# A change to a kernel

A Trainium2 kernel in raw Bass. Each change is traced through the code before it is run; then its result is given, and at the end why.

## The kernel

This version passes the check below. Parts that the changes do not touch are left out, as marked.

~~~python
import numpy as np
import concourse.bass as bass
from concourse import mybir
F32 = mybir.dt.float32
F32R = mybir.dt.float32r
BF16 = mybir.dt.bfloat16
F16 = mybir.dt.float16
I32 = mybir.dt.int32
U32 = mybir.dt.uint32
ALU = mybir.AluOpType
ACT = mybir.ActivationFunctionType
AX = mybir.AxisListType
NTOK, D, HID, NEXP = 2048, 128, 512, 8
NB, SEQ, NHEAD = 8, 256, 16
NPAIR, NONE = 16, 7
NT = 2 * NPAIR + NONE
NTP = 40
KINDS = "PPPPSPPSPPSPPSPPSPPSPPS"
NS = len(KINDS)
SLOTS, PLACE = [], []
for kind in KINDS:
    n, ones = len(PLACE), KINDS[:len(SLOTS)].count("S")
# ... lines 23 to 28 left out
W_N = 1160
STEPS = 4
RING = (0, 1, 2, 4, 5)
GN = 14
C_ID, C_MASK, C_BLK, C_CEN = 0, 128, 256, 384
C_TAB = 512
C_P = 1536
C_IT = 1537
C_K = 1577
C_L = 1593
C_SP = 1657
C_SR = 1680
C_W = 1703
C_T = 1711
C_B = 1727
C_CM = 1731
C_N = 1859
B_IO, B_TRI, B_ONE = 0, 128, 256
B_N = 384
W_Q, W_K, W_V, W_O, W_QS, W_KS, W_E, W_G = 0, 128, 256, 384, 512, 640, 768, 776
W_A = 778
def constants():
    c = np.zeros((128, C_N), np.float32)
    p = np.arange(128)
    c[:, C_ID:C_ID + 128] = np.eye(128)
    c[:, C_MASK:C_MASK + 128] = p[None, :] >= p[:, None]
    same = (p[:, None] // 8) == (p[None, :] // 8)
    c[:, C_BLK:C_BLK + 128] = same
    c[:, C_CEN:C_CEN + 128] = np.eye(128) - same / 8.0
    ex = np.arange(0, 8, 2, dtype=np.float32) / np.float32(8)
    angle = np.power(np.float32(10.0), np.float32(-4.0) * ex).astype(np.float32)
    pos = np.arange(SEQ, dtype=np.float32)
    ang = (pos[None, :] * angle[(p % 8) // 2][:, None]).astype(np.float32).astype(np.float64)
    sgn = np.where(p % 2 == 0, -1.0, 1.0)[:, None]
    g = (1.0 - 2.0 ** (-5.0 - (p // 8)))[:, None]
    up, down = g ** pos[None, :], g ** -pos[None, :].astype(np.float64)
    for n, t in enumerate((np.cos(ang) * up, np.cos(ang) * down, np.sin(ang) * sgn * up, np.sin(ang) * sgn * down)):
        c[:, C_TAB + 256 * n:C_TAB + 256 * (n + 1)] = t
    c[:, C_P] = p
    c[:, C_IT:C_IT + NTP] = np.arange(NTP)
    ends = np.array([PLACE[ts[-1]] for ts in SLOTS])
    c[:, C_SP:C_SP + NS] = ends
    c[:, C_SR:C_SR + NS] = NT - 1 - ends
    c[:, C_K:C_K + 16] = 128 * np.arange(16)
    e = np.arange(8)
    c[:, C_L:C_L + 64] = (e[None, :] < e[:, None]).reshape(1, 64)
    c[:, C_T:C_T + 16] = 128 * np.arange(16)[None, :] + p[:, None] + 1
    c[:, C_W:C_W + 8] = 8 - e[None, :]
    c[:, C_CM:C_CM + 128] = np.eye(128) - 1.0 / 128
    c[:, C_B:C_B + 4] = (p[:, None] // 8) % 4 == np.arange(4)[None, :]
    b = np.zeros((128, B_N), np.float32)
    b[:, B_IO:B_IO + 128] = p[None, :]
    b[:, B_TRI:B_TRI + 128] = p[:, None] < p[None, :]
    b[:, B_ONE:B_ONE + 128] = 1
    return c, b
def moe_retention_kernel(nc, x, wts, wa, w2, cf, cb, out):
    def at(name, cols, dt, off, parts=128):
        return nc.alloc_sbuf_tensor_at(name, [parts, cols], dt, offset=off)
    room, place = [16512], {}
    def sb(name, cols, dt=F32):
        place[name] = room[0]
        t_ = at(name, cols, dt, room[0])
        room[0] += (cols * (2 if dt in (BF16, F16) else 4) + 31) // 32 * 32
        assert room[0] <= 229368, name
        return t_
# ... lines 94 to 104 left out
    ys = [sb(f"ys{i}", 128) for i in range(8)]
    ident = sb("ident", 128)
    gidx, sidx = sb("gidx", NTP, U32), sb("sidx", NTP, U32)
    ex, exi = sb("ex", NS), sb("exi", NS, I32)
    cs, tab, wt = sb("cs", 384), sb("tab", 1024), sb("wt", W_A)
    small, cbs = sb("small", C_CM - C_P), sb("cbs", B_N, F16)
    vsb = sb("vsb", 2048)
    qk, qs = sb("qk", 4096), sb("qs", 4096)
# ... lines 113 to 118 left out
    mv, st, rstd, nb, eps = sb("mv", 32), sb("st", 96), sb("rstd", 16), sb("nb", 16), sb("eps", 2)
    xn = at("xn", 2048, F32, place["w2l2"])
    cbf = at("cbf", B_N, F32, place["w2l1"])
    xrt = at("xrt", 2048, F32, place["w2h0"])
    cen = at("cen", 128, F32, place["w2h1"])
    xnt = at("xnt", 2048, F32, place["h1l0"])
    oh = [at(f"oh{i}", 1024, F16, place["h1h0"] + 2048 * i) for i in range(4)]
    bt = at("bt", 32 * NTP, F16, place["h20"])
    o = [place["h20"] + 2560]
    def scratch(name, cols, dt=F32):
        t_ = at(name, cols, dt, o[0])
        o[0] += (cols * (2 if dt in (BF16, F16) else 4) + 31) // 32 * 32
        return t_
    prod = scratch("prod", 256)
    past = scratch("past", 7 * NS)
    assert o[0] <= place["g2"]
    o[0] = place["g1"]
    sc, s0, s1, eq, cm = (scratch(n, 128) for n in ("sc", "s0", "s1", "eq", "cm"))
    pick = scratch("pick", 256)
    assert o[0] <= place["h1h0"]
    o[0] = place["g2"]
    mx = scratch("mx", 16)
    msk = scratch("msk", 128, F16)
    ce, po, pc, thr, lim, far = (scratch(n, c) for n, c in (("ce", 8), ("po", 16), ("pc", 16), ("thr", 8), ("lim", 8),
                                                            ("far", 8)))
    dst, dsi, dhi, dlo = scratch("dst", 32), scratch("dsi", 32, I32), scratch("dhi", 32, I32), scratch("dlo", 32, I32)
    dtf, dpf = scratch("dtf", 32), scratch("dpf", 32)
    tbg, exb, sel = scratch("tbg", NTP), scratch("exb", NS), scratch("sel", NS)
    tbe = scratch("tbe", NTP)
    assert o[0] <= place["ys0"]
    ps = [nc.alloc_psum_tensor(f"ps{i}", [128, 512], F32) for i in range(8)]
    xnd = nc.dram_tensor("xnd", (NTOK, D), F32, kind="Internal").ap()
    cmask, cblk, ccen = (cs[:, 128 * i:128 * i + 128] for i in range(3))
    pcol = small[:, C_P - C_P:C_P - C_P + 1]
    iot = small[:, C_IT - C_P:C_IT - C_P + NTP]
    end = small[:, C_SP - C_P:C_SP - C_P + NS]
    back_end = small[:, C_SR - C_P:C_SR - C_P + NS]
    k128 = small[:, C_K - C_P:C_K - C_P + 16]
    lm8 = small[:, C_L - C_P:C_L - C_P + 64]
    tok = small[:, C_T - C_P:C_T - C_P + 16]
    wgt = small[:, C_W - C_P:C_W - C_P + 8]
    own = small[:, C_B - C_P:C_B - C_P + 4]
    b_io, b_tri, b_one = (cbs[:, 128 * i:128 * i + 128] for i in range(3))
    S = nc.alloc_semaphore
    V, A, G, T, P = nc.vector, nc.scalar, nc.gpsimd, nc.tensor, nc.sync
    r3 = lambda ap, a, b: ap.rearrange("p (a b) -> p a b", a=a, b=b)
    mm = lambda o_, l, r, s=True, p=True: T.matmul(o_, l, r, start=s, stop=p, skip_group_check=True)
    d_x, d_g, d_w2, d_wa = ([S(f"d_{n}{i}") for i in range(k)] for n, k in
                            (("x", 4), ("g", 8), ("w2", 3), ("wa", 5)))
    d_small, d_id, d_we, d_cen, d_wt, d_tab, d_cs, d_cb, d_xn, d_out, d_s = (
        S(f"d_{n}") for n in ("small", "id", "we", "cen", "wt", "tab", "cs", "cb", "xn", "out", "s"))
    v_eps, v_ec, v_bn, v_mv, v_rs, v_nb, v_xn, v_cb, v_disp, v_bt, v_oh = (
        S(f"v_{n}") for n in ("eps", "ec", "bn", "mv", "rs", "nb", "xn", "cb", "disp", "bt", "oh"))
    v_t, v_rot, v_p, v_smt, v_gn, v_rn = (S(f"v_{n}") for n in ("t", "rot", "p", "smt", "gn", "rn"))
    v_h1l, v_w2h, v_w2l, v_ys = (S(f"v_{n}") for n in ("h1l", "w2h", "w2l", "ys"))
    a_sd, a_xn, a_ev, a_qx, a_kt, a_vm, a_rt, a_sq, a_an, a_y = (
        S(f"a_{n}") for n in ("sd", "xn", "ev", "qx", "kt", "vm", "rt", "sq", "an", "y"))
# ... lines 176 to 191 left out
    TWO = [i for i in range(NS) if len(SLOTS[i]) == 2 or i in (4, 7, 10, 13)]
    steps_of = {i: [2 * TWO.index(i) + 1, 2 * TWO.index(i) + 2] if i in TWO else [] for i in range(NS)}
    parts = lambda i: (steps_of[i][:1], steps_of[i][1:]) if len(SLOTS[i]) == 2 else (steps_of[i],)
    def scored(f):
        b, k = divmod(f, STEPS)
        return [("sc", 8 * b + 2 * k + g) for g in range(4)] if b < NB and k in (0, 2) else []
# ... lines 198 to 209 left out
    def emptied(u):
        kind, t = u
        if kind == "sc":
            return ev_sem(t)
        if kind == "xt":
            return a_xf, t + 1
        if kind == "l1":
            return a_g1, t + 1
        return a_h2, t + 1
    UNITS = [("r", 0), ("r", 1), ("r", 2), ("r", 3), ("x", 0), ("q", 0), ("qs", 0), ("x", 1), ("k", 0), ("ks", 0),
             ("v", 0), ("x", 2), ("q", 1), ("qs", 1), ("k", 1), ("ks", 1), ("v", 1), ("x", 3), ("q", 2), ("qs", 2),
             ("k", 2), ("ks", 2), ("v", 2), ("q", 3), ("qs", 3), ("k", 3), ("ks", 3), ("v", 3)]
    unit = {u: n for n, u in enumerate(UNITS)}
    UBANK = (0, 1, 2, 4, 5, 6, 7)
    ubank = lambda u: ps[UBANK[unit[u] % 7]]
# ... lines 225 to 234 left out
        n = 16 * len(SLOTS[u[1]]) if u[0] == "s" else 16
        added[u] = (total, total + n)
        total += n
    D_MSK, D_DST, D_EXP, D_IDX, D_ALL = 12, 33, 43, 45, 47
    def sync():
        def load_small(i):
            e = nc.sync.value_load(exi[0:1, i:i + 1], min_val=0, max_val=NEXP - 1)
            if i >= 5:
                P.wait_ge(v_ys, last(i - 5) + 1)
            P.dma_start(r3(was[i % 5][:], 4, W_N // 4),
                        wa[bass.ds(e, 1)].rearrange("e p (c k) -> (e p) c k", c=4)).then_inc(d_wa[i % 5], 16)
        def load_second(i):
            e = nc.sync.value_load(exi[0:1, i:i + 1], min_val=0, max_val=NEXP - 1)
            if i >= 3:
                P.wait_ge(t_l2, last(i - 3) + 1)
            P.dma_start(r3(raw[i % 3][:], 4, 512),
                        w2[bass.ds(e, 1)].rearrange("e (c p) k -> p (e c) k", p=128)).then_inc(d_w2[i % 3], 16)
        for i in range(4):
            P.dma_start(xv[:, 4 * i:4 * i + 4, :], xt[:, 4 * i:4 * i + 4, :]).then_inc(d_x[i], 16)
        P.dma_start(small[:], cf[:, C_P:C_CM]).then_inc(d_small, 16)
        P.dma_start(cbf[:], cb).then_inc(d_cb, 16)
        P.dma_start(wt[:, 0:W_E], wts[:, 0:W_E]).then_inc(d_wt, 16)
        P.dma_start(tab[:], cf[:, C_TAB:C_TAB + 1024]).then_inc(d_tab, 16)
        P.dma_start(cs[:], cf[:, 128:512]).then_inc(d_cs, 16)
        P.wait_ge(v_xn, 2)
        P.wait_ge(a_xn, 14)
        P.dma_start(xnd.rearrange("(t p) d -> p t d", p=128), xv).then_inc(d_xn, 16)
        P.dma_start(out, x).then_inc(d_out, 16)
        P.wait_ge(v_disp, D_EXP)
        load_small(0)
        load_second(0)
        load_small(1)
        for t in SLOTS[0]:
            P.wait_ge(d_g[t], 16)
        P.wait_ge(v_cb, 1)
        load_second(1)
        load_small(2)
        P.wait_ge(d_xn, 16)
        P.wait_ge(a_ev, unit["x", 3] + 1)
        load_second(2)
        for i in range(NS - 3):
            load_small(i + 3)
            load_second(i + 3)
    def scalar():
        def sqrt_x(h):
            A.wait_ge(v_mv, 2 * h + 2)
            A.activation(rstd[:, 8 * h:8 * h + 8], mvv[:, 8 * h:8 * h + 8, 1], ACT.Sqrt, bias=eps[:, 0:1]).then_inc(a_sd, 1)
        def norm_x(t):
            if t in (1, 8):
                A.wait_ge(v_nb, t // 8 + 1)
            if t % 4 == 0 or t == 1:
                A.wait_ge(t_u, unit["r", t // 4] + 1)
            c = slice(128 * t, 128 * t + 128)
            A.activation(xn[:, c], xn[:, c], ACT.Identity, bias=nb[:, t:t + 1], scale=rstd[:, t:t + 1]).then_inc(a_xn, 1)
        def empty(u):
            kind, j = u
            A.wait_ge(t_u, unit[u] + 1)
            if kind in ("r", "x", "v"):
                A.copy({"r": xrt, "x": xnt, "v": vsb}[kind][:, 512 * j:512 * j + 512], ubank(u)[:]).then_inc(a_ev, 1)
            else:
                held = (qk if len(kind) == 1 else qs)[:, 1024 * j:1024 * j + 1024]
                n = 0 if kind[0] == "q" else 256
                A.copy(r3(held, 2, 512)[:, :, n:n + 256], r3(ubank(u)[:], 2, 256)).then_inc(a_ev, 1)
        def spread_q(b):
            A.wait_ge(v_rot, b + 1)
            if b >= 2:
                A.wait_ge(t_qk, 8 * (b - 1))
            for m in range(4):
                e = A.activation(r3(qx[b % 2][:], 2, 512)[:, :, 128 * m:128 * m + 128],
                                 r3(qk[:, 512 * b:512 * b + 256], 2, 128), ACT.Copy, scale=own[:, m:m + 1])
            e.then_inc(a_qx, 1)
        def half_b3(i):
            A.wait_ge(d_wa[i % 5], 16 * (i // 5 + 1))
            b3 = was[i % 5][:, W_B3:W_B3 + 128]
            A.activation(b3, b3, ACT.Copy, scale=0.5).then_inc(a_b3, 1)
        def unpack_v(b):
            if b:
                A.wait_ge(t_av, 8 * b)
            else:
                A.wait_ge(g_vz, 2)
                A.wait_ge(a_ev, all_units)
            for c in range(2):
                e = A.copy(vm[c][:].rearrange("p (g m u) -> p g m u", g=4, m=4)[:, :, :, 0:8],
                           vsb[:, 256 * b + 128 * c:256 * b + 128 * c + 128].rearrange("p (g m u) -> p g m u", g=4, m=4))
            e.then_inc(a_vm, 1)
        def copy_kt(b):
            A.wait_ge(t_kt, b + 1)
            if b:
                A.wait_ge(t_s, b)
            A.copy(kt[:], ps[7][:, 256:384]).then_inc(a_kt, 1)
        def copy_rt(b):
            A.wait_ge(t_av, 8 * b + 8)
            if b + 1 < NB:
                A.wait_ge(t_kt, b + 2)
            if b:
                A.wait_ge(t_cen, b)
            A.copy(rt[:], ps[7][:, 0:256]).then_inc(a_rt, 1)
        def square(b):
            A.wait_ge(t_cen, b + 1)
            if b:
                A.wait_ge(t_y, b)
            A.activation(sq[:], ps[6][:, 0:256], ACT.Square).then_inc(a_sq, 1)
        def affine(b):
            A.wait_ge(t_back, b + 1)
            A.activation(sq[:], ps[6][:, 256:512], ACT.Identity, bias=wt[:, W_G + 1:W_G + 2], scale=wt[:, W_G:W_G + 1]).then_inc(a_an, 1)
        def copy_y(b):
            A.wait_ge(t_y, b + 1)
            if b:
                A.wait_ge(d_s, added["y", b - 1][1])
            A.copy(ob[:], ps[6][:, 0:256]).then_inc(a_y, 1)
        def step(f):
            b, k = divmod(f, STEPS)
            before, here = 1 <= b <= NB, b < NB
            if k == 0:
                if before:
                    copy_rt(b - 1)
                if here:
                    copy_kt(b)
                    unpack_v(b)
            if k == 1 and before:
                square(b - 1)
            if k == 3 and before:
                affine(b - 1)
            if k == 0 and 2 <= b < NB + 2:
                copy_y(b - 2)
            if k == 3 and b + 1 < NB:
                spread_q(b + 1)
        def w2_high(i):
            A.wait_ge(d_w2[i % 3], 16 * (i // 3 + 1))
            if i >= 3:
                A.wait_ge(t_l2, last(i - 3) + 1)
            A.copy(w2h[i % 3][:], raw[i % 3][:]).then_inc(a_w2h, 1)
        def copy_xf(i):
            n = wid(i)
            A.wait_ge(t_gT, last(i) + 1)
            if i >= 2:
                A.wait_ge(t_l1, last(i - 2) + 1)
            A.copy(xf[i % 2][:, 0:n], ring(("xt", i))[:, 0:n]).then_inc(a_xf, 1)
# ... lines 373 to 389 left out
        def h1_high(t):
            i = slot_of[t]
            cols = slice(512 * (t - first(i)), 512 * (t - first(i)) + 512)
            A.wait_ge(a_g1, t + 1)
            if i >= 2:
                A.wait_ge(t_l2, last(i - 2) + 1)
            A.copy(h1h[i % 2][:, cols], g1[:, cols]).then_inc(a_h1h, 1)
        def gelu2(t):
            i = slot_of[t]
# ... lines 399 to 408 left out
            e.then_inc(a_h2, 1)
        A.dma_start(ident[:], cf[:, 0:128]).then_inc(d_id, 16)
        A.dma_start(wt[:, W_E:W_A], wts[:, W_E:W_A]).then_inc(d_we, 16)
        A.dma_start(cen[:], cf[:, C_CM:C_N]).then_inc(d_cen, 16)
        A.wait_ge(v_eps, 1)
        A.activation(eps[:, 1:2], eps[:, 0:1], ACT.Sqrt)
# ... lines 415 to 421 left out
        sqrt_x(1)
        for t in range(4, 8):
            norm_x(t)
        empty(("x", 0))
        for t in range(8, 12):
            norm_x(t)
        for u in (("q", 0), ("qs", 0), ("x", 1)):
            empty(u)
        for t in range(12, 16):
            norm_x(t)
        A.activation(eps[:, 1:2], eps[:, 0:1], ACT.Gelu)
        for u in UNITS[8:]:
            empty(u)
        spread_q(0)
# ... lines 436 to 460 left out
    def vector():
        disp = [0]
        def dstep(ins):
            disp[0] += 1
            ins.then_inc(v_disp, 1)
        def chained():
            V.wait_ge(v_disp, disp[0])
# ... lines 468 to 472 left out
        def best(k):
# ... lines 474 to 482 left out
            dstep(V.tensor_tensor(eqv, pd3 if k == 0 else scv, per_t(mx[:]), ALU.is_equal))
            V.wait_ge(d_small, 16)
            chained()
            dstep(V.tensor_tensor(eqv, eqv, per_e(wgt), ALU.mult))
# ... lines 487 to 490 left out
        def chosen():
            chained()
            dstep(V.tensor_tensor(msk[:], pick[:, 0:128], pick[:, 128:256], ALU.add))
# ... lines 494 to 507 left out
            chained()
            dstep(V.tensor_reduce(pc[:], r3(cm[:], 16, 8), AX.X, ALU.add))
        def expert_of_slot():
            dstep(V.tensor_scalar(thr[:], pc[:, 0:8], 2.0, None, ALU.mult))
            chained()
            dstep(V.tensor_tensor(r3(past[:], NS, 7), end.unsqueeze(2).to_broadcast([128, NS, 7]),
                                  thr[:, 1:8].unsqueeze(1).to_broadcast([128, NS, 7]), ALU.is_ge))
            chained()
            dstep(V.tensor_reduce(ex[:], r3(past[:], NS, 7), AX.X, ALU.add))
            chained()
            dstep(V.tensor_tensor(r3(past[:], NS, 7), back_end.unsqueeze(2).to_broadcast([128, NS, 7]),
                                  pc[:, 9:16].unsqueeze(1).to_broadcast([128, NS, 7]), ALU.is_ge))
            chained()
            dstep(V.tensor_reduce(exb[:], r3(past[:], NS, 7), AX.X, ALU.add))
            dstep(V.scalar_tensor_tensor(mx[:, 0:1], po[:, 7:8], 2.0, thr[:, 7:8], ALU.mult, ALU.add))
            chained()
            dstep(V.tensor_tensor(sel[:], end, mx[:, 0:1].to_broadcast([128, NS]), ALU.is_lt))
            dstep(V.tensor_tensor(ex[:], ex[:], exb[:], ALU.subtract))
            chained()
            dstep(V.tensor_tensor(ex[:], ex[:], sel[:], ALU.mult))
            chained()
            dstep(V.tensor_tensor(exi[:], ex[:], exb[:], ALU.add))
        def slots_of_tokens():
            chained()
            dstep(V.tensor_tensor(far[:], pc[:, 0:8], po[:, 0:8], ALU.add))
            chained()
            dstep(V.scalar_tensor_tensor(far[:], far[:], 2.0, pc[:, 8:16], ALU.mult, ALU.add))
            dstep(V.tensor_scalar(lim[:], po[:, 0:8], 256.0, None, ALU.mult))
            chained()
            dstep(V.tensor_scalar(far[:], far[:], -128.0, 128.0 * (NT - 1), ALU.mult, ALU.add))
            dstep(V.tensor_tensor(s1v, r3(psd[:, 0:128], 16, 8), per_e(lim[:]), ALU.is_ge))
            chained()
            dstep(V.tensor_tensor(s1v, s1v, per_e(far[:]), ALU.mult))
            dstep(V.scalar_tensor_tensor(s0v, per_e(pc[:, 0:8]), 256.0, r3(psd[:, 0:128], 16, 8), ALU.mult, ALU.add))
            chained()
            dstep(V.tensor_tensor(s0[:], s0[:], s1[:], ALU.add))
            chained()
            dstep(V.tensor_tensor(r3(prod[:], 2, 128), r3(pick[:], 2, 128),
                                  s0[:].unsqueeze(1).to_broadcast([128, 2, 128]), ALU.mult))
            chained()
            dstep(V.tensor_reduce(dst[:], r3(prod[:], 32, 8), AX.X, ALU.add))
            chained()
            dstep(V.tensor_copy(dsi[:], dst[:]))
            chained()
            dstep(V.tensor_scalar(dhi[:], dsi[:], 7, None, ALU.logical_shift_right))
            dstep(V.tensor_scalar(dlo[:], dsi[:], 127, None, ALU.bitwise_and))
            chained()
            dstep(V.tensor_copy(dtf[:], dhi[:]))
            dstep(V.tensor_copy(dpf[:], dlo[:]))
        def tile_rows(j):
            bt3 = r3(bt[:, 16 * NTP * j:16 * NTP * (j + 1)], 16, NTP)
            if j == 0:
                V.wait_ge(v_disp, D_DST)
            V.tensor_tensor(bt3, iot.unsqueeze(1).to_broadcast([128, 16, NTP]),
                            dtf[:, 16 * j:16 * j + 16].unsqueeze(2).to_broadcast([128, 16, NTP]),
                            ALU.is_equal).then_inc(v_bt, 1)
            V.wait_ge(v_bt, 2 * j + 1)
            V.tensor_tensor(bt3, bt3, tok.unsqueeze(2).to_broadcast([128, 16, NTP]), ALU.mult).then_inc(v_bt, 1)
        def one_hots(q):
            V.wait_ge(v_disp, D_DST)
            V.tensor_tensor(r3(oh[q][:], 8, 128), b_io.unsqueeze(1).to_broadcast([128, 8, 128]),
                            dpf[:, 8 * q:8 * q + 8].unsqueeze(2).to_broadcast([128, 8, 128]),
                            ALU.is_equal).then_inc(v_oh, 1)
        def index_lists():
            V.wait_ge(t_tb, 1)
            dstep(V.tensor_scalar(tbg[:], psd[:, 0:NTP], -1.0, 0.0, ALU.add, ALU.max))
            chained()
            dstep(V.tensor_copy(gidx[:], tbg[:]))
            dstep(V.tensor_scalar(tbe[:], psd[:, 0:NTP], 0.0, 4096.0, ALU.is_equal, ALU.mult))
            chained()
            dstep(V.tensor_tensor(sidx[:], tbe[:], tbg[:], ALU.add))
        def stats(g):
            V.wait_ge(d_x[g], 16)
            for t in range(4 * g, 4 * g + 4):
                e = V.bn_stats(st[:, 6 * t:6 * t + 6], xn[:, 128 * t:128 * t + 128])
            e.then_inc(v_bn, 1)
            V.wait_ge(v_bn, g + 1)
            for t in range(4 * g, 4 * g + 4):
                e = V.bn_aggr(mv[:, 2 * t:2 * t + 2], st[:, 6 * t:6 * t + 6])
            e.then_inc(v_mv, 1)
        def scales(h):
            hs = slice(8 * h, 8 * h + 8)
            V.wait_ge(a_sd, h + 1)
            V.reciprocal(rstd[:, hs], rstd[:, hs]).then_inc(v_rs, 1)
            V.wait_ge(v_rs, h + 1)
            V.scalar_tensor_tensor(nb[:, hs], mvv[:, hs, 0], -1.0, rstd[:, hs], ALU.mult, ALU.mult).then_inc(v_nb, 1)
        def norm_x(t):
            V.wait_ge(t_u, unit["r", t // 4] + 1)
            c = slice(128 * t, 128 * t + 128)
            V.tensor_scalar(xn[:, c], xn[:, c], mv[:, 2 * t:2 * t + 1], rstd[:, t:t + 1], ALU.subtract,
                            ALU.mult).then_inc(v_xn, 1)
        def rotate(b):
            w = slice(512 * b, 512 * b + 512)
            V.wait_ge(a_ev, unit["ks", b // 2] + 1)
            V.wait_ge(d_tab, 16)
            V.tensor_tensor(qk[:, w], qk[:, w], tab[:, 0:512], ALU.mult).then_inc(v_t, 1)
            V.tensor_tensor(qs[:, w], qs[:, w], tab[:, 512:1024], ALU.mult).then_inc(v_t, 1)
            V.wait_ge(v_t, 2 * b + 2)
            V.tensor_tensor(qk[:, w], qk[:, w], qs[:, w], ALU.add).then_inc(v_rot, 1)
        def evac(n):
            V.wait_ge(t_qk, n + 1)
            if n >= 4:
                V.wait_ge(t_av, n - 3)
            V.wait_ge(d_cs, 16)
            V.tensor_tensor(r3(pt[n % 4][:], 4, 128), r3(ring(("sc", n))[:], 4, 128),
                            cmask.unsqueeze(1).to_broadcast([128, 4, 128]), ALU.mult).then_inc(v_p, 1)
        def mask_s(b):
            V.wait_ge(t_s, b + 1)
            if b:
                V.wait_ge(t_cross, b)
            V.tensor_tensor(smt[:], ps[7][:, 384:512], cblk, ALU.mult).then_inc(v_smt, 1)
        def norm(b):
            V.wait_ge(a_sq, b + 1)
            if b:
                V.wait_ge(v_rn, b)
            V.tensor_reduce(vr[:], r3(sq[:], 32, 8), AX.X, ALU.add).then_inc(v_gn, 1)
            V.wait_ge(v_gn, GN * b + 1)
            V.tensor_scalar(hv[:], vr[:], -0.0625, -0.5e-5, ALU.mult, ALU.add).then_inc(v_gn, 1)
            V.tensor_scalar(vr[:], vr[:], 0.125, 1e-5, ALU.mult, ALU.add).then_inc(v_gn, 1)
            V.wait_ge(v_gn, GN * b + 3)
            V.tensor_scalar(tn[:].bitcast(I32), vr[:].bitcast(I32), 1, None, ALU.logical_shift_right).then_inc(v_gn, 1)
            V.wait_ge(v_gn, GN * b + 4)
            V.tensor_scalar(yn[:].bitcast(I32), tn[:].bitcast(I32), -1, 1597463007, ALU.mult, ALU.add).then_inc(v_gn, 1)
# ... lines 631 to 642 left out
        def step(f):
            b, k = divmod(f, STEPS)
            if k == 1 and b < NB:
                mask_s(b)
            if k in (0, 2) and b < NB:
                for n in range(8 * b + 2 * k, 8 * b + 2 * k + 4):
                    evac(n)
            if k == 1 and b + 1 < NB:
                rotate(b + 1)
            if k == 2 and 1 <= b <= NB:
                norm(b - 1)
        def h1_low(t):
            i = slot_of[t]
            cols = slice(512 * (t - first(i)), 512 * (t - first(i)) + 512)
            V.wait_ge(a_h1h, 2 * pairs_to[i] - 1 + t - first(i))
            if i >= 2:
                V.wait_ge(t_l2, last(i - 2) + 1)
            V.tensor_tensor(h1l[i % 2][:, cols], g1[:, cols], h1h[i % 2][:, cols], ALU.subtract).then_inc(v_h1l, 1)
        def w2_low(i, half):
            cols = slice(1024 * half, 1024 * half + 1024)
            if i:
                V.wait_ge(a_w2h, pairs_to[i] - 1)
            else:
                V.wait_ge(v_w2h, 1)
            V.tensor_tensor(w2l[i % 3][:, cols], raw[i % 3][:, cols], w2h[i % 3][:, cols].bitcast(F32),
                            ALU.subtract).then_inc(v_w2l, 1)
        def w2_high_first():
            V.wait_ge(d_w2[0], 16)
            V.tensor_copy(w2h[0][:], raw[0][:]).then_inc(v_w2h, 1)
        def out3(t):
            i = slot_of[t]
            V.wait_ge(t_l3, last(i) + 1)
            if t >= 8:
                V.wait_ge(d_s, added["s", slot_of[t - 8]][1])
            half = 128 * (t - first(i))
            V.wait_ge(a_b3, i + 1)
            V.scalar_tensor_tensor(ys[t % 8][:], ps[3][:, half:half + 128], 0.5, was[i % 5][:, W_B3:W_B3 + 128], ALU.mult,
                                   ALU.add).then_inc(v_ys, 1)
        V.memset(eps[:], 1e-5).then_inc(v_eps, 1)
        stats(0)
        V.wait_ge(t_ec, 1)
# ... lines 684 to 690 left out
        scales(1)
        V.wait_ge(d_cb, 16)
        V.tensor_copy(cbs[:], cbf[:]).then_inc(v_cb, 1)
        best(0)
# ... lines 695 to 697 left out
        slots_of_tokens()
        expert_of_slot()
        tile_rows(0)
        one_hots(0)
        one_hots(1)
        tile_rows(1)
        one_hots(2)
        one_hots(3)
        index_lists()
        rotate(0)
        w2_high_first()
# ... lines 709 to 733 left out
        def gather(t):
            if t >= 8:
                G.wait_ge(t_gT, t - 7)
            c = PLACE[t]
            G.indirect_dma_start(xg[t % 8][:], None, xnd,
                                 bass.IndirectOffsetOnAxis(ap=gidx[:, c:c + 1], axis=0)).then_inc(d_g[t % 8], 16)
        def scatter(i):
            for t in SLOTS[i]:
                c = PLACE[t]
                G.wait_ge(v_ys, t + 1)
                if added["s", i][0]:
                    G.wait_ge(d_s, added["s", i][0])
                else:
                    G.wait_ge(d_out, 16)
                G.indirect_dma_start(out, bass.IndirectOffsetOnAxis(ap=sidx[:, c:c + 1], axis=0), ys[t % 8][:], None,
                                     bounds_check=NTOK - 1, oob_is_err=False, compute_op=ALU.add).then_inc(d_s, 16)
        def add_y(b):
            G.wait_ge(a_y, b + 1)
            if added["y", b][0]:
                G.wait_ge(d_s, added["y", b][0])
            else:
                G.wait_ge(d_out, 16)
            G.dma_start(ov[b], ob[:].rearrange("p (c d) -> p c d", c=2), accum_op=ALU.add).then_inc(d_s, 16)
        def step(f):
            b, k = divmod(f, STEPS)
            if k == 0 and 2 <= b < NB + 2:
                add_y(b - 2)
# ... lines 761 to 780 left out
    def tensor():
        def empty_bank(u):
            if unit[u] >= 7:
                T.wait_ge(a_ev, unit[u] - 6)
            return ubank(u)
        def keep_running(n):
            mm(ps[7][:, 0:n], vm[0][:, 0:128], vm[0][:, 0:n])
        def centre_experts():
            T.wait_ge(d_we, 16)
            T.wait_ge(d_cen, 16)
            mm(ps[7][:, 0:8], cen[:], wt[:, W_E:W_E + 8]).then_inc(t_ec, 1)
        def transpose_raw(g):
            if g == 0:
                T.wait_ge(d_id, 16)
            bank = empty_bank(("r", g))
            T.wait_ge(d_x[g], 16)
            for t in range(4 * g, 4 * g + 4):
                e = T.transpose(bank[:, 128 * (t % 4):128 * (t % 4) + 128], xn[:, 128 * t:128 * t + 128], ident[:])
            e.then_inc(t_u, 1)
        def transpose_x(g):
            bank = empty_bank(("x", g))
            if g == 0:
                T.wait_ge(v_xn, 2)
            T.wait_ge(a_xn, 4 * g + 2)
            for t in range(4 * g, 4 * g + 4):
                e = T.transpose(bank[:, 128 * (t % 4):128 * (t % 4) + 128], xn[:, 128 * t:128 * t + 128], ident[:])
            e.then_inc(t_u, 1)
        def expert_scores(g):
            T.wait_ge(a_ev, unit["r", g] + 1)
            if g == 0:
                T.wait_ge(v_ec, 1)
            for t in range(4 * g, 4 * g + 4):
                e = mm(psd[:, 8 * t:8 * t + 8], xrt[:, 128 * t:128 * t + 128], ec[:])
            if g == 3:
                e.then_inc(t_sc, 1)
        def project(kind, j):
            bank = empty_bank((kind, j))
            T.wait_ge(a_ev, unit["x", j] + 1)
            if kind == "q" and j == 0:
                T.wait_ge(d_wt, 16)
            w = {"q": W_Q, "qs": W_QS, "k": W_K, "ks": W_KS}[kind]
            mm(bank[:], wt[:, w:w + 128], xnt[:, 512 * j:512 * j + 512]).then_inc(t_u, 1)
        def project_v(j):
            bank = empty_bank(("v", j))
            for k in range(4):
                e = mm(bank[:, 128 * k:128 * k + 128], xnt[:, 512 * j + 128 * k:512 * j + 128 * k + 128],
                       wt[:, W_V:W_V + 128])
            e.then_inc(t_u, 1)
        def count_slots():
            mv3 = r3(msk[:], 16, 8)
            T.wait_ge(v_disp, D_MSK)
            T.wait_ge(v_cb, 1)
            mm(psd[:, 0:128], b_tri, msk[:], True, False)
            for t in range(16):
                e = mm(r3(psd[:, 8 * (t + 1):136], 16 - t, 8), b_one, mv3[:, t:t + 1, :].to_broadcast([128, 16 - t, 8]),
                       False, t == 15)
            e.then_inc(t_cnt, 1)
        def place_tokens(q):
            T.wait_ge(v_bt, 2 if q < 2 else 4)
            T.wait_ge(v_oh, q + 1)
            for i in range(8 * q, 8 * q + 8):
                e = mm(psd[:, 0:NTP], oh[q][:, 128 * (i % 8):128 * (i % 8) + 128], bt[:, NTP * i:NTP * i + NTP], i == 0,
                       i == 31)
            if q == 3:
                e.then_inc(t_tb, 1)
        def k_trans(b):
            T.wait_ge(v_rot, b + 1)
            if b == 0:
                T.wait_ge(a_ev, all_units)
            T.transpose(ps[7][:, 256:384], qk[:, 512 * b + 256:512 * b + 384], ident[:]).then_inc(t_kt, 1)
        def s_mat(b):
            T.wait_ge(a_kt, b + 1)
            mm(ps[7][:, 384:512], kt[:], vsb[:, 256 * b:256 * b + 128]).then_inc(t_s, 1)
        def score(b, c):
            T.wait_ge(a_qx, b + 1)
            k0 = 512 * b + 256 + 128 * c
            for g in range(4):
                bank = free_bank(("sc", 8 * b + 4 * c + g))
                rows = slice(32 * g, 32 * g + 32)
                mm(bank[:], qk[rows, k0:k0 + 128], qx[b % 2][rows, 512 * c:512 * c + 512]).then_inc(t_qk, 1)
        def cross(b):
            T.wait_ge(v_smt, b + 1)
            mm(ps[7][:, 128:256], smt[:], qk[:, 512 * b + 128:512 * b + 256], True, False).then_inc(t_cross, 1)
        def av(b, c):
            T.wait_ge(a_vm, b + 1)
# ... lines 866 to 877 left out
        def centre(b):
            T.wait_ge(a_rt, b + 1)
            if b:
                T.wait_ge(a_y, b)
            for c in range(2):
                e = mm(ps[6][:, 128 * c:128 * c + 128], rt[:, 128 * c:128 * c + 128], ccen)
            e.then_inc(t_cen, 1)
        def back(b):
            T.wait_ge(v_rn, b + 1)
            for c in range(2):
                e = T.transpose(ps[6][:, 256 + 128 * c:384 + 128 * c], rn[:, 128 * c:128 * c + 128], ident[:])
            e.then_inc(t_back, 1)
        def w_out(b):
            T.wait_ge(a_an, b + 1)
            for c in range(2):
                e = mm(ps[6][:, 128 * c:128 * c + 128], sq[:, 128 * c:128 * c + 128], wt[:, W_O:W_O + 128])
            e.then_inc(t_y, 1)
        def step(f):
            b, k = divmod(f, STEPS)
            before, here = 1 <= b <= NB, b < NB
            if k == 0:
                if here:
                    k_trans(b)
                    score(b, 0)
                if 2 <= b < NB + 2:
                    w_out(b - 2)
            elif k == 1:
                if here:
                    av(b, 0)
                    s_mat(b)
                if before:
                    centre(b - 1)
            elif k == 2 and here:
                score(b, 1)
            elif k == 3:
                if here:
                    cross(b)
                    av(b, 1)
                if before:
                    back(b - 1)
        def free_bank(u):
            n = big[u]
            if n >= 5:
                T.wait_ge(*emptied(order[n - 5]))
            return ring(u)
        def trans_x(i):
            bank = free_bank(("xt", i))
            for t in SLOTS[i]:
                T.wait_ge(d_g[t % 8], 16 * (t // 8 + 1))
                half = 128 * (t - first(i))
                T.transpose(bank[:, half:half + 128], xg[t % 8][:], ident[:]).then_inc(t_gT, 1)
        def layer1(t):
            i = slot_of[t]
            n = wid(i)
            T.wait_ge(a_xf, i + 1)
            T.wait_ge(d_wa[i % 5], 16 * (i // 5 + 1))
            bank = free_bank(("l1", t))
            for k in range(512 // n):
                c = 512 // n * (t - first(i)) + k
                e = mm(bank[:, n * k:n * k + n], was[i % 5][:, W_1 + 128 * c:W_1 + 128 * c + 128], xf[i % 2][:, 0:n])
            e.then_inc(t_l1, 1)
# ... lines 939 to 964 left out
        def layer3(t):
# ... lines 966 to 968 left out
            if i == 0:
                T.wait_ge(v_disp, D_ALL)
            if i:
                T.wait_ge(v_ys, last(i - 1) + 1)
# ... lines 973 to 987 left out
        expert_scores(2)
        expert_scores(3)
        transpose_x(0)
        keep_running(256)
        project("q", 0)
        project("qs", 0)
        transpose_x(1)
        count_slots()
        project("k", 0)
        project("ks", 0)
        project_v(0)
        transpose_x(2)
        for kind in ("q", "qs", "k", "ks"):
            project(kind, 1)
        project_v(1)
        transpose_x(3)
        for kind in ("q", "qs", "k", "ks"):
            project(kind, 2)
        project_v(2)
        place_tokens(0)
        place_tokens(1)
        project("q", 3)
        project("qs", 3)
        place_tokens(2)
        place_tokens(3)
        project("k", 3)
        project("ks", 3)
        project_v(3)
        step(0)
        trans_x(0)
# ... lines 1018 to 1036 left out
        def _(eng):
            sync()
        @block.scalar
        def _(eng):
            scalar()
        @block.vector
        def _(eng):
            vector()
        @block.gpsimd
        def _(eng):
            gpsimd()
        @block.tensor
        def _(eng):
            tensor()
def kernel(**inputs):
    import concourse.bacc as bacc
    from concourse.bass_utils import run_bass_kernel_spmd
    a = {k: np.asarray(v) for k, v in inputs.items()}
    cf, cb = constants()
    swapped = lambda w: w.reshape(64, 2, 128)[:, ::-1].reshape(128, 128).T
    cols = lambda v: v.reshape(8, 4, 128).transpose(0, 2, 1)
    rows = lambda w: w.reshape(8, 4, 128, -1).transpose(0, 2, 1, 3).reshape(8, 128, -1)
    arrays = {
        "x": a["L0_attn_x"].reshape(NTOK, D),
        "wts": np.concatenate([a["L0_attn_WQ"].reshape(128, 128).T, a["L0_attn_WK"].reshape(128, 128).T,
                               a["L0_attn_WV"].reshape(128, 128).T, a["L0_attn_WO"],
                               swapped(a["L0_attn_WQ"]), swapped(a["L0_attn_WK"]), a["L0_ffn_expert_tokens"].T,
                               a["L0_attn_gamma"][:, None], a["L0_attn_beta"][:, None]], axis=1),
        "wa": np.concatenate([a["L0_ffn_W1"], cols(a["L0_ffn_b1"]), cols(a["L0_ffn_b2"]), rows(a["L0_ffn_W3"]),
                              np.broadcast_to(a["L0_ffn_b3"][:, None, :], (8, 128, 128))], axis=2),
# ... lines 1067 to 1071 left out
    aps = {k: nc.dram_tensor(f"in_{k}", v.shape, mybir.dt.from_np(v.dtype), kind="ExternalInput").ap()
           for k, v in arrays.items()}
    out = nc.dram_tensor("out_0", (NTOK, D), F32, kind="ExternalOutput").ap()
# ... lines 1075 to 1078 left out
~~~

## The check

Each version is built for the chip and then run in the instruction-level simulator with its race detector on. The run must end, and the outputs must be finite and agree with the reference within bounds. A version can fail by a data race, a semaphore race, a deadlock, NaN or inf, wrong values, a read of memory that it has not written, or a refusal by the build. The simulator fills memory that was never written with NaN and refuses most reads of bytes that still belong to an earlier tile. The race detector takes semaphore waits and drains, with what follows from them, as order. Queue order serves between TensorE's matmuls and transposes, except in the row-tile case below; on another engine it does not order a compute instruction's write after an earlier compute instruction's read, whatever the distance. It also counts as data races, when nothing orders them, two engines on one PSUM bank and 32-partition quadrant, reads included; two matmuls from different row tiles of one tiling mode into one bank and quadrant; and two Pool instructions in which different Q7 cores both read or both write the same 16 partitions, the cores being counted from each operand's start partition. A wait on an engine's compute instruction covers its earlier compute instructions. Most reads of SBUF or PSUM bytes last written under another tensor's name are refused, padding included.

## Change 1, to the kernel above

~~~diff
--- before.py
+++ after.py
@@ -37,16 +37,16 @@
 C_K = 1577
 C_L = 1593
 C_SP = 1657
-C_SR = 1680
-C_W = 1703
-C_T = 1711
-C_B = 1727
-C_CM = 1731
-C_N = 1859
+C_SR = 1658
+C_W = 1659
+C_T = 1667
+C_B = 1683
+C_CM = 1687
+C_N = 1815
 B_IO, B_TRI, B_ONE = 0, 128, 256
 B_N = 384
-W_Q, W_K, W_V, W_O, W_QS, W_KS, W_E, W_G = 0, 128, 256, 384, 512, 640, 768, 776
-W_A = 778
+W_Q, W_K, W_V, W_O, W_E, W_G = 0, 128, 256, 384, 512, 520
+W_A = 522
 def constants():
     c = np.zeros((128, C_N), np.float32)
     p = np.arange(128)
@@ -67,8 +67,8 @@
     c[:, C_P] = p
     c[:, C_IT:C_IT + NTP] = np.arange(NTP)
     ends = np.array([PLACE[ts[-1]] for ts in SLOTS])
-    c[:, C_SP:C_SP + NS] = ends
-    c[:, C_SR:C_SR + NS] = NT - 1 - ends
+    c[:NS, C_SP] = ends / 2
+    c[:NS, C_SR] = NT - 1 - ends
     c[:, C_K:C_K + 16] = 128 * np.arange(16)
     e = np.arange(8)
     c[:, C_L:C_L + 64] = (e[None, :] < e[:, None]).reshape(1, 64)
@@ -105,7 +105,7 @@
     ys = [sb(f"ys{i}", 128) for i in range(8)]
     ident = sb("ident", 128)
     gidx, sidx = sb("gidx", NTP, U32), sb("sidx", NTP, U32)
-    ex, exi = sb("ex", NS), sb("exi", NS, I32)
+    exi = sb("exi", 1, I32)
     cs, tab, wt = sb("cs", 384), sb("tab", 1024), sb("wt", W_A)
     small, cbs = sb("small", C_CM - C_P), sb("cbs", B_N, F16)
     vsb = sb("vsb", 2048)
@@ -130,7 +130,7 @@
         o[0] += (cols * (2 if dt in (BF16, F16) else 4) + 31) // 32 * 32
         return t_
     prod = scratch("prod", 256)
-    past = scratch("past", 7 * NS)
+    past, fb, sel = scratch("past", 14), scratch("fb", 2), scratch("sel", 1)
     assert o[0] <= place["g2"]
     o[0] = place["g1"]
     sc, s0, s1, eq, cm = (scratch(n, 128) for n in ("sc", "s0", "s1", "eq", "cm"))
@@ -139,11 +139,10 @@
     o[0] = place["g2"]
     mx = scratch("mx", 16)
     msk = scratch("msk", 128, F16)
-    ce, po, pc, thr, lim, far = (scratch(n, c) for n, c in (("ce", 8), ("po", 16), ("pc", 16), ("thr", 8), ("lim", 8),
-                                                            ("far", 8)))
+    ce, po, pc, lim, far = (scratch(n, c) for n, c in (("ce", 8), ("po", 16), ("pc", 16), ("lim", 8), ("far", 8)))
     dst, dsi, dhi, dlo = scratch("dst", 32), scratch("dsi", 32, I32), scratch("dhi", 32, I32), scratch("dlo", 32, I32)
     dtf, dpf = scratch("dtf", 32), scratch("dpf", 32)
-    tbg, exb, sel = scratch("tbg", NTP), scratch("exb", NS), scratch("sel", NS)
+    tbg = scratch("tbg", NTP)
     tbe = scratch("tbe", NTP)
     assert o[0] <= place["ys0"]
     ps = [nc.alloc_psum_tensor(f"ps{i}", [128, 512], F32) for i in range(8)]
@@ -151,8 +150,8 @@
     cmask, cblk, ccen = (cs[:, 128 * i:128 * i + 128] for i in range(3))
     pcol = small[:, C_P - C_P:C_P - C_P + 1]
     iot = small[:, C_IT - C_P:C_IT - C_P + NTP]
-    end = small[:, C_SP - C_P:C_SP - C_P + NS]
-    back_end = small[:, C_SR - C_P:C_SR - C_P + NS]
+    half_end = small[0:NS, C_SP - C_P:C_SP - C_P + 1]
+    back_end = small[0:NS, C_SR - C_P:C_SR - C_P + 1]
     k128 = small[:, C_K - C_P:C_K - C_P + 16]
     lm8 = small[:, C_L - C_P:C_L - C_P + 64]
     tok = small[:, C_T - C_P:C_T - C_P + 16]
@@ -165,8 +164,8 @@
     mm = lambda o_, l, r, s=True, p=True: T.matmul(o_, l, r, start=s, stop=p, skip_group_check=True)
     d_x, d_g, d_w2, d_wa = ([S(f"d_{n}{i}") for i in range(k)] for n, k in
                             (("x", 4), ("g", 8), ("w2", 3), ("wa", 5)))
-    d_small, d_id, d_we, d_cen, d_wt, d_tab, d_cs, d_cb, d_xn, d_out, d_s = (
-        S(f"d_{n}") for n in ("small", "id", "we", "cen", "wt", "tab", "cs", "cb", "xn", "out", "s"))
+    d_small, d_id, d_we, d_cen, d_wt, d_tab, d_cs, d_cb, d_xn, d_qs, d_out, d_s = (
+        S(f"d_{n}") for n in ("small", "id", "we", "cen", "wt", "tab", "cs", "cb", "xn", "qs", "out", "s"))
     v_eps, v_ec, v_bn, v_mv, v_rs, v_nb, v_xn, v_cb, v_disp, v_bt, v_oh = (
         S(f"v_{n}") for n in ("eps", "ec", "bn", "mv", "rs", "nb", "xn", "cb", "disp", "bt", "oh"))
     v_t, v_rot, v_p, v_smt, v_gn, v_rn = (S(f"v_{n}") for n in ("t", "rot", "p", "smt", "gn", "rn"))
@@ -216,9 +215,8 @@
         if kind == "l1":
             return a_g1, t + 1
         return a_h2, t + 1
-    UNITS = [("r", 0), ("r", 1), ("r", 2), ("r", 3), ("x", 0), ("q", 0), ("qs", 0), ("x", 1), ("k", 0), ("ks", 0),
-             ("v", 0), ("x", 2), ("q", 1), ("qs", 1), ("k", 1), ("ks", 1), ("v", 1), ("x", 3), ("q", 2), ("qs", 2),
-             ("k", 2), ("ks", 2), ("v", 2), ("q", 3), ("qs", 3), ("k", 3), ("ks", 3), ("v", 3)]
+    UNITS = [("r", 0), ("r", 1), ("r", 2), ("r", 3), ("x", 0), ("x", 1), ("q", 0), ("v", 0), ("k", 0), ("x", 2), ("q", 1),
+             ("k", 1), ("v", 1), ("x", 3), ("q", 2), ("k", 2), ("v", 2), ("q", 3), ("k", 3), ("v", 3)]
     unit = {u: n for n, u in enumerate(UNITS)}
     UBANK = (0, 1, 2, 4, 5, 6, 7)
     ubank = lambda u: ps[UBANK[unit[u] % 7]]
@@ -235,20 +233,25 @@
         n = 16 * len(SLOTS[u[1]]) if u[0] == "s" else 16
         added[u] = (total, total + n)
         total += n
-    D_MSK, D_DST, D_EXP, D_IDX, D_ALL = 12, 33, 43, 45, 47
+    D_MSK, D_DST, D_EXP, D_IDX, D_ALL = 12, 33, 39, 41, 43
     def sync():
         def load_small(i):
-            e = nc.sync.value_load(exi[0:1, i:i + 1], min_val=0, max_val=NEXP - 1)
+            e = nc.sync.value_load(exi[i:i + 1, 0:1], min_val=0, max_val=NEXP - 1)
             if i >= 5:
                 P.wait_ge(v_ys, last(i - 5) + 1)
             P.dma_start(r3(was[i % 5][:], 4, W_N // 4),
                         wa[bass.ds(e, 1)].rearrange("e p (c k) -> (e p) c k", c=4)).then_inc(d_wa[i % 5], 16)
         def load_second(i):
-            e = nc.sync.value_load(exi[0:1, i:i + 1], min_val=0, max_val=NEXP - 1)
+            e = nc.sync.value_load(exi[i:i + 1, 0:1], min_val=0, max_val=NEXP - 1)
             if i >= 3:
                 P.wait_ge(t_l2, last(i - 3) + 1)
             P.dma_start(r3(raw[i % 3][:], 4, 512),
                         w2[bass.ds(e, 1)].rearrange("e (c p) k -> p (e c) k", p=128)).then_inc(d_w2[i % 3], 16)
+        def swap(j):
+            P.wait_ge(a_ev, unit["k", j] + 1)
+            c = slice(1024 * j, 1024 * j + 1024)
+            for h in range(2):
+                P.dma_start(qs[h:128:2, c], qk[1 - h:128:2, c]).then_inc(d_qs, 16)
         for i in range(4):
             P.dma_start(xv[:, 4 * i:4 * i + 4, :], xt[:, 4 * i:4 * i + 4, :]).then_inc(d_x[i], 16)
         P.dma_start(small[:], cf[:, C_P:C_CM]).then_inc(d_small, 16)
@@ -260,12 +263,16 @@
         P.wait_ge(a_xn, 14)
         P.dma_start(xnd.rearrange("(t p) d -> p t d", p=128), xv).then_inc(d_xn, 16)
         P.dma_start(out, x).then_inc(d_out, 16)
+        swap(0)
+        swap(1)
         P.wait_ge(v_disp, D_EXP)
         load_small(0)
         load_second(0)
-        load_small(1)
+        swap(2)
+        swap(3)
         for t in SLOTS[0]:
             P.wait_ge(d_g[t], 16)
+        load_small(1)
         P.wait_ge(v_cb, 1)
         load_second(1)
         load_small(2)
@@ -292,9 +299,8 @@
             if kind in ("r", "x", "v"):
                 A.copy({"r": xrt, "x": xnt, "v": vsb}[kind][:, 512 * j:512 * j + 512], ubank(u)[:]).then_inc(a_ev, 1)
             else:
-                held = (qk if len(kind) == 1 else qs)[:, 1024 * j:1024 * j + 1024]
-                n = 0 if kind[0] == "q" else 256
-                A.copy(r3(held, 2, 512)[:, :, n:n + 256], r3(ubank(u)[:], 2, 256)).then_inc(a_ev, 1)
+                n = 0 if kind == "q" else 256
+                A.copy(r3(qk[:, 1024 * j:1024 * j + 1024], 2, 512)[:, :, n:n + 256], r3(ubank(u)[:], 2, 256)).then_inc(a_ev, 1)
         def spread_q(b):
             A.wait_ge(v_rot, b + 1)
             if b >= 2:
@@ -422,14 +428,14 @@
         sqrt_x(1)
         for t in range(4, 8):
             norm_x(t)
+        A.activation(eps[:, 1:2], eps[:, 0:1], ACT.Gelu)
         empty(("x", 0))
         for t in range(8, 12):
             norm_x(t)
-        for u in (("q", 0), ("qs", 0), ("x", 1)):
+        for u in (("x", 1), ("q", 0), ("v", 0)):
             empty(u)
         for t in range(12, 16):
             norm_x(t)
-        A.activation(eps[:, 1:2], eps[:, 0:1], ACT.Gelu)
         for u in UNITS[8:]:
             empty(u)
         spread_q(0)
@@ -508,25 +514,15 @@
             chained()
             dstep(V.tensor_reduce(pc[:], r3(cm[:], 16, 8), AX.X, ALU.add))
         def expert_of_slot():
-            dstep(V.tensor_scalar(thr[:], pc[:, 0:8], 2.0, None, ALU.mult))
-            chained()
-            dstep(V.tensor_tensor(r3(past[:], NS, 7), end.unsqueeze(2).to_broadcast([128, NS, 7]),
-                                  thr[:, 1:8].unsqueeze(1).to_broadcast([128, NS, 7]), ALU.is_ge))
-            chained()
-            dstep(V.tensor_reduce(ex[:], r3(past[:], NS, 7), AX.X, ALU.add))
-            chained()
-            dstep(V.tensor_tensor(r3(past[:], NS, 7), back_end.unsqueeze(2).to_broadcast([128, NS, 7]),
-                                  pc[:, 9:16].unsqueeze(1).to_broadcast([128, NS, 7]), ALU.is_ge))
-            chained()
-            dstep(V.tensor_reduce(exb[:], r3(past[:], NS, 7), AX.X, ALU.add))
-            dstep(V.scalar_tensor_tensor(mx[:, 0:1], po[:, 7:8], 2.0, thr[:, 7:8], ALU.mult, ALU.add))
-            chained()
-            dstep(V.tensor_tensor(sel[:], end, mx[:, 0:1].to_broadcast([128, NS]), ALU.is_lt))
-            dstep(V.tensor_tensor(ex[:], ex[:], exb[:], ALU.subtract))
-            chained()
-            dstep(V.tensor_tensor(ex[:], ex[:], sel[:], ALU.mult))
-            chained()
-            dstep(V.tensor_tensor(exi[:], ex[:], exb[:], ALU.add))
+            dstep(V.tensor_scalar(past[0:NS, 0:7], pc[0:NS, 1:8], half_end, None, ALU.is_le))
+            dstep(V.tensor_scalar(past[0:NS, 7:14], pc[0:NS, 9:16], back_end, None, ALU.is_le))
+            dstep(V.tensor_scalar(sel[0:NS], pc[0:NS, 7:8], po[0:NS, 7:8], half_end, ALU.add, ALU.is_gt))
+            chained()
+            dstep(V.tensor_reduce(fb[0:NS], r3(past[0:NS], 2, 7), AX.X, ALU.add))
+            chained()
+            dstep(V.tensor_scalar(fb[0:NS, 0:1], fb[0:NS, 0:1], fb[0:NS, 1:2], sel[0:NS], ALU.subtract, ALU.mult))
+            chained()
+            dstep(V.tensor_tensor(exi[0:NS], fb[0:NS, 0:1], fb[0:NS, 1:2], ALU.add))
         def slots_of_tokens():
             chained()
             dstep(V.tensor_tensor(far[:], pc[:, 0:8], po[:, 0:8], ALU.add))
@@ -555,19 +551,18 @@
             dstep(V.tensor_copy(dtf[:], dhi[:]))
             dstep(V.tensor_copy(dpf[:], dlo[:]))
         def tile_rows(j):
-            bt3 = r3(bt[:, 16 * NTP * j:16 * NTP * (j + 1)], 16, NTP)
             if j == 0:
                 V.wait_ge(v_disp, D_DST)
-            V.tensor_tensor(bt3, iot.unsqueeze(1).to_broadcast([128, 16, NTP]),
+            V.tensor_tensor(r3(bt[:, 16 * NTP * j:16 * NTP * (j + 1)], 16, NTP),
+                            iot.unsqueeze(1).to_broadcast([128, 16, NTP]),
                             dtf[:, 16 * j:16 * j + 16].unsqueeze(2).to_broadcast([128, 16, NTP]),
                             ALU.is_equal).then_inc(v_bt, 1)
-            V.wait_ge(v_bt, 2 * j + 1)
-            V.tensor_tensor(bt3, bt3, tok.unsqueeze(2).to_broadcast([128, 16, NTP]), ALU.mult).then_inc(v_bt, 1)
-        def one_hots(q):
-            V.wait_ge(v_disp, D_DST)
-            V.tensor_tensor(r3(oh[q][:], 8, 128), b_io.unsqueeze(1).to_broadcast([128, 8, 128]),
-                            dpf[:, 8 * q:8 * q + 8].unsqueeze(2).to_broadcast([128, 8, 128]),
-                            ALU.is_equal).then_inc(v_oh, 1)
+        def tokens_by_place(q):
+            for k in range(8):
+                i = 8 * q + k
+                e = V.tensor_scalar(oh[q][:, 128 * k:128 * k + 128], b_io, dpf[:, i:i + 1], tok[:, i % 16:i % 16 + 1],
+                                    ALU.is_equal, ALU.mult)
+            e.then_inc(v_oh, 1)
         def index_lists():
             V.wait_ge(t_tb, 1)
             dstep(V.tensor_scalar(tbg[:], psd[:, 0:NTP], -1.0, 0.0, ALU.add, ALU.max))
@@ -598,7 +593,7 @@
                             ALU.mult).then_inc(v_xn, 1)
         def rotate(b):
             w = slice(512 * b, 512 * b + 512)
-            V.wait_ge(a_ev, unit["ks", b // 2] + 1)
+            V.wait_ge(d_qs, 32 * (b // 2 + 1))
             V.wait_ge(d_tab, 16)
             V.tensor_tensor(qk[:, w], qk[:, w], tab[:, 0:512], ALU.mult).then_inc(v_t, 1)
             V.tensor_tensor(qs[:, w], qs[:, w], tab[:, 512:1024], ALU.mult).then_inc(v_t, 1)
@@ -698,11 +693,11 @@
         slots_of_tokens()
         expert_of_slot()
         tile_rows(0)
-        one_hots(0)
-        one_hots(1)
+        tokens_by_place(0)
+        tokens_by_place(1)
         tile_rows(1)
-        one_hots(2)
-        one_hots(3)
+        tokens_by_place(2)
+        tokens_by_place(3)
         index_lists()
         rotate(0)
         w2_high_first()
@@ -818,7 +813,7 @@
             T.wait_ge(a_ev, unit["x", j] + 1)
             if kind == "q" and j == 0:
                 T.wait_ge(d_wt, 16)
-            w = {"q": W_Q, "qs": W_QS, "k": W_K, "ks": W_KS}[kind]
+            w = W_Q if kind == "q" else W_K
             mm(bank[:], wt[:, w:w + 128], xnt[:, 512 * j:512 * j + 512]).then_inc(t_u, 1)
         def project_v(j):
             bank = empty_bank(("v", j))
@@ -836,7 +831,7 @@
                        False, t == 15)
             e.then_inc(t_cnt, 1)
         def place_tokens(q):
-            T.wait_ge(v_bt, 2 if q < 2 else 4)
+            T.wait_ge(v_bt, 1 if q < 2 else 2)
             T.wait_ge(v_oh, q + 1)
             for i in range(8 * q, 8 * q + 8):
                 e = mm(psd[:, 0:NTP], oh[q][:, 128 * (i % 8):128 * (i % 8) + 128], bt[:, NTP * i:NTP * i + NTP], i == 0,
@@ -988,30 +983,23 @@
         expert_scores(2)
         expert_scores(3)
         transpose_x(0)
+        transpose_x(1)
         keep_running(256)
         project("q", 0)
-        project("qs", 0)
-        transpose_x(1)
+        project_v(0)
         count_slots()
         project("k", 0)
-        project("ks", 0)
-        project_v(0)
-        transpose_x(2)
-        for kind in ("q", "qs", "k", "ks"):
-            project(kind, 1)
-        project_v(1)
-        transpose_x(3)
-        for kind in ("q", "qs", "k", "ks"):
-            project(kind, 2)
-        project_v(2)
+        for j in (1, 2):
+            transpose_x(j + 1)
+            project("q", j)
+            project("k", j)
+            project_v(j)
         place_tokens(0)
         place_tokens(1)
         project("q", 3)
-        project("qs", 3)
+        project("k", 3)
         place_tokens(2)
         place_tokens(3)
-        project("k", 3)
-        project("ks", 3)
         project_v(3)
         step(0)
         trans_x(0)
@@ -1053,14 +1041,13 @@
     from concourse.bass_utils import run_bass_kernel_spmd
     a = {k: np.asarray(v) for k, v in inputs.items()}
     cf, cb = constants()
-    swapped = lambda w: w.reshape(64, 2, 128)[:, ::-1].reshape(128, 128).T
     cols = lambda v: v.reshape(8, 4, 128).transpose(0, 2, 1)
     rows = lambda w: w.reshape(8, 4, 128, -1).transpose(0, 2, 1, 3).reshape(8, 128, -1)
     arrays = {
         "x": a["L0_attn_x"].reshape(NTOK, D),
         "wts": np.concatenate([a["L0_attn_WQ"].reshape(128, 128).T, a["L0_attn_WK"].reshape(128, 128).T,
                                a["L0_attn_WV"].reshape(128, 128).T, a["L0_attn_WO"],
-                               swapped(a["L0_attn_WQ"]), swapped(a["L0_attn_WK"]), a["L0_ffn_expert_tokens"].T,
+                               a["L0_ffn_expert_tokens"].T,
                                a["L0_attn_gamma"][:, None], a["L0_attn_beta"][:, None]], axis=1),
         "wa": np.concatenate([a["L0_ffn_W1"], cols(a["L0_ffn_b1"]), cols(a["L0_ffn_b2"]), rows(a["L0_ffn_W3"]),
                               np.broadcast_to(a["L0_ffn_b3"][:, None, :], (8, 128, 128))], axis=2),
~~~

### Trace

1. Hunks in order.
 - Column constants: `C_SP` and `C_SR` shrink to one column each; `W_QS` and `W_KS` go, so `W_A` is 522.
 - `c[:NS, C_SP] = ends / 2`: one slot per partition.
 - `exi` becomes [128, 1]; `ex`, `thr` and `exb` go; `past`, `fb` and `sel` become small scratch.
 - `half_end` and `back_end` are [23, 1] views.
 - New semaphore `d_qs`.
 - `UNITS` has 20 entries, without `qs` and `ks`.
 - `D_EXP, D_IDX, D_ALL` become 39, 41, 43.
 - `value_load` reads `exi[i:i+1, 0:1]`; `swap(j)` fills `qs` from `qk` by two DMAs; `load_small(1)` moves later.
 - ScalarE evacuates q and k only; the Gelu table call moves.
 - `expert_of_slot` is rewritten, `tile_rows` halves, and `tokens_by_place` replaces `one_hots`.
 - `rotate` waits on `d_qs`; TensorE order, `v_bt` counts and host weights follow.

2. Do the columns still tile? `C_SP` 1657, `C_SR` 1658, `C_W` 1659 to 1667, `C_T` to 1683, `C_B` to 1687, `C_CM` to 1815. `small` has 151 columns. `wts` holds 4·128 + 8 + 2 = 522 columns, equal to `W_A`. Both agree.

3. Do the `v_disp` counts hold? `D_DST` is 33, at the end of `slots_of_tokens`. The new `expert_of_slot` has three steps, then reduce, subtract-multiply and add: six, giving 39. `index_lists` gives `tbg` 40, `gidx` 41, `tbe` 42, `sidx` 43. All constants match.

4. Is the expert arithmetic unchanged? The old test `end >= 2*pc` becomes `pc <= end/2` through `half_end`, and the second keeps `pc <= back_end`. `sel` was `end < 2*po + 2*pc` and is now `pc + po > end/2`. `fb` column 0 becomes (ex − exb)·sel, and `exi` adds exb. All operands sit on partitions 0 to 22, and the pointer scalars are fp32. `chained()` stands before each dependent stage, and `slots_of_tokens` has already waited past `pc` and `po`. `small` was waited for by `V.wait_ge(d_small, 16)`. `P.wait_ge(v_disp, D_EXP)` precedes the first `value_load`, with `exi` complete.

5. Does moving `tok` into the one-hot change the lists? `oh` now holds 0 or a token number 1 to 2048, exact in fp16, and `bt` holds 0 or 1. For i = 0, 17 and 31 the column `i % 16` is 0, 1 and 15, as the former broadcast over 16 gave. The removed wait on `D_DST` stands in `tile_rows(0)`, earlier on the same engine. `v_bt` is 1 after j = 0 and 2 after j = 1, and `T.wait_ge(v_bt, 1 if q < 2 else 2)` matches. One `v_oh` increment per q rides the eighth instruction, and a wait on it covers the seven before.

6. Does the TensorE order follow `UNITS`? Indices: r 0–3, x0 4, x1 5, q0 6, v0 7, k0 8, x2 9, q1 10, k1 11, v1 12, x3 13, q2 14, k2 15, v2 16, q3 17, k3 18, v3 19. The issue is x0, x1, q0, v0, k0, then x2, q1, k1, v1, x3, q2, k2, v2, q3, k3, v3: equal. ScalarE empties x0, x1, q0, v0, then `UNITS[8:]`: equal. `project_v(0)` has no wait on x of its own, but `project("q", 0)` just before waits for x0 and `d_wt`.

7. Can the new order lock up? `transpose_x(1)` needs `a_xn` 6, and norms 4 to 7 precede `empty(("x", 0))` on ScalarE. `transpose_x(2)` needs 10, and norms 8 to 11 precede `empty(("x", 1))`. Banks: q0 takes ps[7] after `keep_running`, both on TensorE. v0 reuses ps[0] after `a_ev` 1. `swap(0)` needs `a_ev` 9, which needs `count_slots` and hence VectorE's early dispatch steps, none of which wait on `d_qs`. `swap(1)` needs 12. `swap(2)` and `swap(3)` need 16 and 19. k3 needs only `place_tokens(1)` before it. The printed lines show no cycle.

8. Does `swap` write the right bytes? For h = 0, `qs[0:128:2]` takes `qk[1:128:2]`; for h = 1 the odd rows take the even ones, 64 rows each. That is the pair exchange the host's `swapped` used to make. Each slice is 1024 columns, the two batches 2j and 2j+1. q precedes k in the evacuation order, so `a_ev` at `unit["k", j] + 1` covers both. Partitions are walked by dim 0, as the Trainium skill's DMA page requires for SBUF sides. The Trainium skill does not say that a row step of two there is refused for a DMA.

9. What meets the wait in `rotate`? `P.dma_start(qs[h:128:2, c], ...).then_inc(d_qs, 16)` runs twice per swap, so one swap adds 32 and all four add 128. `rotate(0)` has `V.wait_ge(d_qs, 32 * (b // 2 + 1))`, which is 32. Is `swap(1)` held back until `swap(0)` has landed, or until that wait has passed? The sync queue has `swap(0)` and then `swap(1)`, and the only wait between is `P.wait_ge(a_ev, unit["k", j] + 1)`, namely `a_ev` ≥ 12. That is ScalarE evacuation progress, which depends on TensorE and ScalarE, not on `d_qs`. Nothing closes the question here.

10. Could queue order on sync close it? The Trainium skill's DMA page says completion is not FIFO per issuing engine, that a DMA's 16 increments come from engines finishing independently, and that two in-flight DMAs sharing a semaphore can let a lower threshold pass early. So 32 may consist of, say, 24 from `swap(0)` and 8 from `swap(1)`. `rotate(0)` would then multiply `qs[:, 0:512]` while a row of `swap(0)` is still arriving, and write `qk` that it is still reading.

11. Which counts do the later trips wait for? `rotate(2)` waits for 64; the waits of `swap(2)` are `v_disp` 39 and `a_ev` 16, neither of which follows the `d_qs` wait or the landing of `swap(1)`. `rotate(4)` waits for 96. Only `rotate(6)`, at 128, needs the full total. By contrast the neighbouring streams use separate slots: `d_x` has four semaphores, and `d_g[t % 8]` is reused only after `t_gT`.

12. Remaining places. The Gelu table call moves after `sqrt_x(1)`, so the sqrt inputs are unaffected. `load_small(1)` moves behind the gather waits, and the gathers rest on `d_xn`, issued earlier. No fault in either.

13. Weighing. Arithmetic, counts, banks and unit order close. The open place is `d_qs`: a wait for 32 that increments of `swap(0)` and `swap(1)` can both meet, with no order between the second swap and the wait. The unordered access to `qs` and `qk` follows from that same wait, so the semaphore is met first. The forecast is a semaphore race at `rotate(0)`, with the data race as its consequence.

Verdict before the run: it fails with a semaphore race (chance of passing: 8 in 100).

### Result

The version failed with a semaphore race.

~~~text
SemaphoreRace: DVE (I-1928) waits for semaphore $129 d_qs >= 32, which can be met by SP (I-178) (incremented it to 16), SP (I-179) (incremented it to 32) and also by SP (I-216) (incremented it to 112), SP (I-217) (incremented it to 128): on hardware the wait may pass after either.
~~~

## Trying a fix

Steps 9 to 11 found this: `rotate` waits for a count on the shared `d_qs`. I-178 and I-179 are `swap(0)`, counting 16 and 32; I-216 and I-217, counting 112 and 128, are `swap(3)`. Each swap needs its own semaphore, leaving no foreign increments.

~~~diff
--- before.py
+++ after.py
@@ -163,8 +163,8 @@
     r3 = lambda ap, a, b: ap.rearrange("p (a b) -> p a b", a=a, b=b)
     mm = lambda o_, l, r, s=True, p=True: T.matmul(o_, l, r, start=s, stop=p, skip_group_check=True)
-    d_x, d_g, d_w2, d_wa = ([S(f"d_{n}{i}") for i in range(k)] for n, k in
-                            (("x", 4), ("g", 8), ("w2", 3), ("wa", 5)))
-    d_small, d_id, d_we, d_cen, d_wt, d_tab, d_cs, d_cb, d_xn, d_qs, d_out, d_s = (
-        S(f"d_{n}") for n in ("small", "id", "we", "cen", "wt", "tab", "cs", "cb", "xn", "qs", "out", "s"))
+    d_x, d_g, d_w2, d_wa, d_qs = ([S(f"d_{n}{i}") for i in range(k)] for n, k in
+                            (("x", 4), ("g", 8), ("w2", 3), ("wa", 5), ("qs", 4)))
+    d_small, d_id, d_we, d_cen, d_wt, d_tab, d_cs, d_cb, d_xn, d_out, d_s = (
+        S(f"d_{n}") for n in ("small", "id", "we", "cen", "wt", "tab", "cs", "cb", "xn", "out", "s"))
     v_eps, v_ec, v_bn, v_mv, v_rs, v_nb, v_xn, v_cb, v_disp, v_bt, v_oh = (
         S(f"v_{n}") for n in ("eps", "ec", "bn", "mv", "rs", "nb", "xn", "cb", "disp", "bt", "oh"))
@@ -252,5 +252,5 @@
             c = slice(1024 * j, 1024 * j + 1024)
             for h in range(2):
-                P.dma_start(qs[h:128:2, c], qk[1 - h:128:2, c]).then_inc(d_qs, 16)
+                P.dma_start(qs[h:128:2, c], qk[1 - h:128:2, c]).then_inc(d_qs[j], 16)
         for i in range(4):
             P.dma_start(xv[:, 4 * i:4 * i + 4, :], xt[:, 4 * i:4 * i + 4, :]).then_inc(d_x[i], 16)
@@ -594,5 +594,5 @@
         def rotate(b):
             w = slice(512 * b, 512 * b + 512)
-            V.wait_ge(d_qs, 32 * (b // 2 + 1))
+            V.wait_ge(d_qs[b // 2], 32)
             V.wait_ge(d_tab, 16)
             V.tensor_tensor(qk[:, w], qk[:, w], tab[:, 0:512], ALU.mult).then_inc(v_t, 1)
~~~

Each `d_qs[j]` now receives 16 from each half of one swap and nothing else, so 32 means that both halves have landed. Batches 2j and 2j+1 wait on it before `rotate` writes `qk` or reads `qs`. Three more semaphores are allocated, and no new wait can form a cycle. The remaining risk is another fault behind the first, likely only in the left-out lines. A pass is expected. Chance of passing: 84 in 100.

The patched version passed the check.

The pass confirms that four separate `d_qs` semaphores remove the race, and no second fault showed in the simulator, in the left-out lines either; the patched version was not run on a chip. The patch cures the fault: each wait for 32 now needs both halves of its own swap. It gives up no overlap and no part of the change, only three more semaphores. The try's sentence that each swap needs its own semaphore is too strict: with one `d_qs`, holding each later swap back until the earlier swaps' count has been reached would also give the missing order. That was not run.

## Why change 1 failed

For a wait for at least a count, an uncounted increment that is not known to have landed and is large enough to stand in for a counted one is safe only if ordered after the wait or after the counted increments, as the check judges it; the later swap had neither order. Before the change no DMA filled `qs`: ScalarE did, and `rotate` waited on `a_ev`. By the argument of step 10 the results on a chip could be wrong (not run).

The trace in hindsight. The forecast was right, and steps 9 and 10 decided it. One slip, which changes nothing: step 11 says that only `rotate(6)` needs the full total, but `rotate(7)` waits for 128 too. Recounted: `UNITS` gives k at 8, 11, 15 and 18, so the swaps wait for `a_ev` 9, 12, 16 and 19; `D_EXP` is 33 + 6 = 39. Step 9 named `swap(1)` as the rival, whereas the message's totals are those of `swap(3)`; the missing order is the same. The patched version differs from the failing one only in `d_qs`, so its pass settles, for the simulator, step 7's question of a lock-up and step 8's of the row step of two. Step 7 rested partly on left-out lines.

To carry over. When several increments share one semaphore and a wait takes a partial total, check that each uncounted increment is ordered after that wait or after the increments it counts; otherwise add that order or give each group in flight its own semaphore.
